# A change to a kernel

A Trainium2 kernel in raw Bass. Each change is traced through the code before it is run; then its result is given, and at the end why.

## The inputs

From the reference program:

~~~python
kernel_name = 'mk_adaln_d1_jaxref_r8_c929d4'
~~~

The reference program's inputs, by name, type and shape:

~~~text
L0_attn_x: float32 [16, 256, 128]
L0_attn_ln1_w: float32 [128]
L0_attn_Wq: float32 [128, 128]
L0_attn_Wk: float32 [128, 128]
L0_attn_Wv: float32 [128, 128]
L0_attn_rel_bias: float32 [32, 16]
L0_attn_scale: float32 [16]
L0_attn_Wo: float32 [128, 128]
L0_attn_ln2_w: float32 [128]
L0_attn_W1: float32 [128, 512]
L0_attn_W2: float32 [512, 128]
L0_ffn_gate_w: float32 [32, 128]
L0_ffn_w1: float32 [32, 128, 96]
L0_ffn_w3: float32 [32, 128, 96]
L0_ffn_w2: float32 [32, 96, 128]
L0_ffn_e_bias: float32 [32]
L0_c: float32 [16, 128]
L0_wmod: float32 [128, 768]
~~~

## The kernel

This version passes the check below. Parts that the changes do not touch are left out, as marked.

~~~python
from contextlib import ExitStack
import math
import numpy as np
import concourse.bass as bass
from concourse import mybir
ALU = mybir.AluOpType
ACT = mybir.ActivationFunctionType
F32 = mybir.dt.float32
BF16 = mybir.dt.bfloat16
I32 = mybir.dt.int32
U32 = mybir.dt.uint32
AX_X = mybir.AxisListType.X
RMAX = bass.bass_isa.ReduceOp.max
P = 128
NB, SEQ, D = 16, 256, 128
TPB = SEQ // P
NT = NB * TPB
H, HD = 16, 8
HID = 512
NBUCKET, MAXDIST = 32, 128
NE, TOPK, INNER = 32, 4, 96
LN_EPS, RMS_EPS, KQ_EPS = 1e-5, 1e-6, 1e-6
MASKED = -1e30
SAFE = -1.0
RL = 3 * P
UNITS = H // 2
HW = SEQ + P
UW = 2 * HW
QH = 4
DW = 144
YROWS = NT * P * TOPK
PARTS = 2
FIRST_PART = 12
NV = PARTS * NE
REGION = max(FIRST_PART, NB - FIRST_PART) * SEQ + P
DUMMY = NV * REGION
XTILES = NT * TOPK + NV
XG = 4
SLOTS = 64
LIVES = YROWS // (SLOTS * P)
YGROUP = 4
PGROUPS = FIRST_PART * TPB * TOPK // YGROUP
XSTEPS = XTILES // XG
GROUP = 4
BUFS = 8
PTILES = [FIRST_PART * TPB * TOPK + NE, (NB - FIRST_PART) * TPB * TOPK + NE]
NPAIR = NB // 2
S_A, S_B = 0, 2
PRE, CTX = 4, 6
def bucket_one_hot():
    out = np.zeros((NBUCKET, RL), np.float32)
    exact = NBUCKET // 2
    for d in range(1, SEQ):
        if d < exact:
            n = d
        else:
            big = np.log(np.float32(d) / np.float32(exact)) / np.float32(np.log(MAXDIST / exact))
            n = min(exact + int(np.float32(big * np.float32(NBUCKET - exact))), NBUCKET - 1)
        out[n, d + P - 1] = 1.0
    return out
def build(nc, x, ln1_w, Wq, Wk, Wv, rel_bias, scale, Wo, ln2_w, W1, W2, gate_w, w1, w3, w2, e_bias, c, wmod,
          onehot, out):
    ctx = ExitStack()
    with ctx:
        def sb(name, shape, dt=F32):
            return ctx.enter_context(nc.sbuf_tensor(name, shape, dt))
        def sem(name):
            return ctx.enter_context(nc.semaphore(name))
        def dram(name, shape):
            return nc.dram_tensor(name, shape, F32, kind="Internal").ap()
# ... lines 71 to 75 left out
        table = nc.dram_tensor("table", (PARTS, 4, P), I32, kind="Internal").ap()
        ident = sb("ident", [P, P])
        identb = sb("identb", [P, P], BF16)
        tri = sb("tri", [P, P], BF16)
# ... lines 80 to 106 left out
        X = sb("X", [P, NT, D])
        YQ = sb("YQ", [P, NT * D + GROUP * TPB * TOPK * DW])
        Y = YQ[:, 0:NT * D].rearrange("p (n d) -> p n d", d=D)
        BIAS = sb("BIAS", [P, UNITS, UW])
# ... lines 111 to 119 left out
        XH = sb("XH", [P, TPB, D])
        early = sb("early", [P, 2 * SEQ + UW])
        hT = [early[:, i * SEQ:(i + 1) * SEQ] for i in range(2)]
        HB = [sb(f"HB{i}", [P, TPB, D]) for i in range(2)]
        ssq = [sb(f"ssq{i}", [P, TPB]) for i in range(2)]
        hsq = sb("hsq", [P, TPB, D])
        QKN = sb("QKN", [P, 2 * TPB * P])
        QKR = sb("QKR", [P, 2 * TPB * P])
        sq = QKR
        RAW = [sb(f"RAW{i}", [P, TPB, 3 * D]) for i in range(2)]
        head_of = sb("head_of", [P, H])
        hmask = sb("hmask", [P, QH])
        QKT = YQ[:, NT * D:]
        QM = [QKT[:, i * (QH + 1) * SEQ:i * (QH + 1) * SEQ + QH * SEQ].rearrange("p (j t) -> p j t", j=QH)
              for i in range(2)]
        KT = [QKT[:, i * (QH + 1) * SEQ + QH * SEQ:(i + 1) * (QH + 1) * SEQ] for i in range(2)]
        VW = H // 4 * 32 + 16
        V = [sb(f"V{i}", [P, TPB, H // 4, VW]) for i in range(2)]
        v_flat = [V[i][:, :, :, :].rearrange("p t g x -> p t (g x)") for i in range(2)]
        NARG = 2 * TPB * H + TPB
# ... lines 140 to 144 left out
        L = [sb(f"L{i}", [P, UW]) for i in range(2)]
        LM = early[:, 2 * SEQ:]
        PR = [sb(f"PR{i}", [P, UW]) for i in range(4)]
        YT = sb("YT", [P, H // 8, SEQ])
        rden = sb("rden", [P, TPB, H])
        yss = sb("yss", [P, NT])
        YN = sb("YN", [P, TPB, D])
        YNT = sb("YNT", [P, SEQ])
# ... lines 153 to 161 left out
        ROWN = TPB * TOPK * DW
        h2_flat = [f[:, i * ROWN:(i + 1) * ROWN] for f, n in ((QKT, 4), (moda_flat, 3), (early, 1)) for i in range(n)]
        ROWS = [f.rearrange("p (t k w) -> p t k w", t=TPB, k=TOPK) for f in h2_flat]
        H2T = [YNT[:, :], YN[:, :, :].rearrange("p t d -> p (t d)")]
        H2E = [m[:, :, :].rearrange("p t d -> p (t d)") for m in (HB[1], hsq)]
        def h2t(b, n):
            return H2E[b] if at(b, 0, 1) else H2T[n % 2]
        XN = [QKN[:, i * SEQ:(i + 1) * SEQ].rearrange("p (t d) -> p t d", t=TPB) for i in range(2)]
# ... lines 170 to 175 left out
        OH = [sb(f"OH{i}", [P, TPB, TOPK, NE], BF16) for i in range(2)]
        OHT = sb("OHT", [P, TPB, TOPK, NE])
# ... lines 178 to 211 left out
        sg = [L[i][:, 0:XG * INNER] for i in range(2)]
        aa = [QKN[:, 0:XG * INNER], QKR[:, 0:XG * INNER]]
        aT = [hid[1][:, 0:2, :].rearrange("p a b -> p (a b)"), YT[:, :, :].rearrange("p a b -> p (a b)")]
        yidx = sb("yidx", [P, SLOTS + YGROUP], I32)
        tag = [sb(f"tag{i}", [P, XG, 2]) for i in range(4)]
        G = [f[:, i * TPB * TOPK * D:(i + 1) * TPB * TOPK * D].rearrange("p (t k d) -> p t k d", t=TPB, k=TOPK)
             for f, n in ((moda_flat, 4), (gates[0].rearrange("p b d -> p (b d)"), 2), (early, 1), (hid_flat[0], 1),
                          (w13, 6), (w2r[:, :, :].rearrange("p e d -> p (e d)"), 2)) for i in range(n)]
        EARLY = 8
        acc = [v_flat[0].rearrange("p t x -> p (t x)")[:, i * SEQ:(i + 1) * SEQ].rearrange(
            "p (t d) -> p t d", t=TPB) for i in range(4)]
        STEPS_M, STEPS_R, STEPS_G = 4, 11, 15
        def summed_on_pe(b):
            return b % 3 != 2
        PS = ctx.enter_context(nc.psum_tensor("PS", [P, 8, 512], F32))
        names = """ld_c ld_wm ident_ready ld_x0 ld_x ld_w ld_wo ld_v ld_b ld_e pool_c pool_s pool_n
# ... lines 228 to 230 left out
            ys_ready yr_ready pool_y xh_ready h_scaled h_ready h_kept xt_done hT_ready qkv_done raw_done sq_done ss_ready rs_done v_ready
            qn_done qkt_done
            qkt_act qkt_dve qk_done l_ready g_max g_in g_dve exp_done pv_done yt_ready o2_done o3_done o4_done
            ynt_ready o5_done y_ready
            c_s m_t m_tev m_hid relu_act w1_scaled m_z z_done
# ... lines 236 to 242 left out
        def at(b, *batches):
            return isinstance(b, int) and b in batches
        def bank(b, n=512, m=0):
            return PS[:, b, m:m + n]
        def pair_of(b, n):
            return [(b, n), (b + 1, n + 1)]
        ROW_BANKS = (0, 4)
        pairs = [pair_of(2 * k, 2 * (k % 2)) for k in range(NPAIR)]
        def scattered(n, batches=NB):
            return 16 * TPB * TOPK * len([b for b in range(batches) if b % BUFS == n])
        def part_of(b):
            return 0 if b < FIRST_PART else 1
        def all_turns(eng, turn, entered=False):
            def pair(k):
                return pairs[k] if 0 <= k < NPAIR else []
            def one(k):
                turn(pair(k), pair(k - 1), pair(k - 2) if k > 2 else [], pair(k + 1), k)
            for k in range(3 if entered else 2, NPAIR + 2):
                one(k)
        def z_bank(b, n, t):
            return bank(CTX + 1, P, SEQ + t * P) if at(b, 0, 1) else bank(3 + 4 * (n % 2), P, t * P)
        def settle(eng):
            eng.sem_inc(s["settled"], 1)
        class Steps:
            def __init__(self, eng, name, start=0, alone=False):
                self.eng, self.sem, self.n, self.at, self.alone = eng, s[name], start, 0, alone
            def __call__(self, ins):
                ins.then_inc(self.sem, 1)
                self.n += 1
                return ins
            def wait(self):
                self.eng.wait_ge(self.sem, self.at + self.n)
                if self.alone:
                    settle(self.eng)
# ... lines 277 to 293 left out
        def mean_var(dve, step, r, mean=mean, var=var, tmp=rstd, st1=st1, st2=st2):
            step.wait()
            step(dve.tensor_tensor(st1[:, r], stats[:, r, 1], stats[:, r, 4], ALU.add))
            step(dve.tensor_tensor(st2[:, r], stats[:, r, 1], stats[:, r, 4], ALU.subtract))
            step(dve.tensor_tensor(tmp[:, r], stats[:, r, 2], stats[:, r, 5], ALU.add))
            step.wait()
            step(dve.tensor_scalar(mean[:, r], st1[:, r], 0.5, None, ALU.mult))
            step(dve.scalar_tensor_tensor(st2[:, r], st2[:, r], 0.25, st2[:, r], ALU.mult, ALU.mult))
            step.wait()
            step(dve.scalar_tensor_tensor(var[:, r], tmp[:, r], 1.0 / D, st2[:, r], ALU.mult, ALU.add))
        def load_many(engine, table, at, top, n=8):
            return nc.values_load_multi_w_load_instructions(
                table[:, bass.ds(at, n)], engines=[engine], min_val=0, max_val=top,
                skip_runtime_bounds_check_because="every entry is clamped where the table is made")[1]
        def row_stats(dve, step, src):
            for n in range(NT):
                last = dve.bn_stats(stats[:, n, :], src[:, n, :])
            step(last)
        def tok(buf, b, t=0, n=1):
            return buf[:, bass.ds(b * TPB + t, n), :]
        def tok1(buf, b, t):
            return tok(buf, b, t).rearrange("p a d -> p (a d)")
        @block.sync
        def _(sp):
# ... lines 318 to 332 left out
            def rows_of_mod(first, n):
                return bass.AP(mod_rows.tensor, first * 6 * D, [[0, P], [6 * D, n], [1, 2 * D]])
            sp.dma_start(moda[:, 0:4, :, :].rearrange("p b m d -> p b (m d)"), rows_of_mod(0, 4)).then_inc(s["ld_moda0"], 16)
            sp.wait_ge(s["wr_dist"], 16)
            def replicate(j):
                sp.dma_start(dist_rep[j::QH, :, :].rearrange("h p l -> p h l"),
                             bass.AP(dist_row.tensor, j * RL, [[0, P], [QH * RL, QH], [1, RL]])
                             ).then_inc(s[f"rep_dist{j}"], 16)
            def skew(j):
                sp.wait_ge(s[f"rep_dist{j}"], 16)
                heads = BIAS[:, 2 * j:2 * j + 2, :].rearrange("p u (i w) -> p (u i) w", w=HW)
                for first, w in ((0, SEQ), (SEQ, P)):
                    src = bass.AP(dist_rep.tensor, j * P * RL + P, [[RL - 1, P], [QH * P * RL, QH], [1, w]])
                    sp.dma_start(heads[:, :, first:first + w], src).then_inc(s[f"ld_bias{j}"], 16)
# ... lines 347 to 365 left out
            sp.dma_start(bass.AP(xs.tensor, (REGION - P) * DW, [[DW, P], [REGION * DW, NV], [1, DW]]),
                         pad_row[:, :].unsqueeze(1).to_broadcast([P, NV, DW])).then_inc(s["zero_done"], 16)
            sp.dma_start(xs[DUMMY:DUMMY + P, :], pad_row[:, :]).then_inc(s["zero_done"], 16)
            sp.wait_ge(s["md_pe"], 1)
# ... lines 370 to 378 left out
            def zero_behind(first):
                for row in load_many(mybir.EngineType.SP, pads, first, DUMMY):
                    sp.dma_start(xs[bass.ds(row, P), :], pad_row[:, :]).then_inc(s["pad_done"], 16)
            def table_out(part):
                sp.wait_ge(s["t_ready"], part + 1)
                sp.dma_start(table[part].rearrange("j p -> p j"), tv[:, part, :], allow_slow_non_contiguous=True).then_inc(s["wr_t"], 16)
            def table_in(part):
                sp.wait_ge(s["wr_t"], 16 * (part + 1))
                n = 3 if part else 4
                sp.dma_start(treg[0:1, part:part + 2 * n - 1:2, :], table[part:part + 1, 0:n, :]).then_inc(s["ld_t"], 16)
                if part:
                    g = slice(PGROUPS, SLOTS * LIVES // YGROUP)
                    sp.dma_start(treg[0:1, 6, g], table[part:part + 1, 3, g]).then_inc(s["ld_t"], 16)
# ... lines 392 to 399 left out
            def rows_at(i):
                return load_many(mybir.EngineType.SP, rows_of, i * XG, DUMMY)
            def load_pair(rows, buf):
                for j in range(2 * XG):
                    sp.dma_start(xg[buf + j // XG][:, j % XG, :],
                                 xs[bass.ds(rows[j], P), :]).then_inc(s[f"x_rows{buf + j // XG}"], 16)
# ... lines 406 to 411 left out
            def load_four(i):
                for pair in range(2):
                    rows = rows_at(i + 2 * pair + 4)
                    sp.wait_ge(s["xt_ev"], i + 2 * pair + 2 + 2)
                    load_pair(rows, 2 * pair)
# ... lines 417 to 442 left out
        def _(pool):
# ... lines 444 to 482 left out
            STEPS_N = 13
            Y_STEPS, STATS_STEPS = 14, 20
            def scale_h(b, par):
                pool.wait_ge(s["xh_ready"], b + 1)
                settle(pool)
                pool.tensor_tensor(HB[par][:, :, :], XH[:, :, :], moda[:, bass.ds(b, 1), 1, :].to_broadcast([P, TPB, D]),
                                   ALU.mult).then_inc(s["h_scaled"], 1)
            def shift_h(b, par):
                pool.wait_ge(s["h_scaled"], b + 1)
                settle(pool)
                pool.tensor_tensor(HB[par][:, :, :], HB[par][:, :, :],
                                   moda[:, bass.ds(b, 1), 0, :].to_broadcast([P, TPB, D]), ALU.add).then_inc(s["h_ready"], 1)
            def keep_h(b, par):
                pool.wait_ge(s["h_ready"], b + 1)
                settle(pool)
                pool.tensor_copy(tok(Y, b, 0, TPB), HB[par][:, :, :]).then_inc(s["h_kept"], 1)
            def h_rows(b, par):
                if b >= 2:
                    pool.wait_ge(s["hT_ready"], b - 1)
                    settle(pool)
                scale_h(b, par)
                shift_h(b, par)
                keep_h(b, par)
            def squares(b, par):
                pool.wait_ge(s["raw_done"], b + 1)
                settle(pool)
                qk = RAW[par][:, :, 0:2 * D].rearrange("p t (q d) -> p t q d", q=2)
                pool.tensor_tensor(sq[:, :].rearrange("p (q t d) -> p t q d", q=2, t=TPB), qk, qk,
                                   ALU.mult).then_inc(s["sq_done"], 1)
            def norms(b, hb=None, par=None):
# ... lines 513 to 518 left out
                step(pool.tensor_tensor(arg[:, 0:nqk].rearrange("p (q t h) -> p q t h", q=2, t=TPB),
                                        nt1[:, 0:nqk].rearrange("p (q t h) -> p q t h", q=2, t=TPB),
                                        em[:, :].unsqueeze(1).unsqueeze(3).to_broadcast([P, 2, TPB, H]), ALU.add))
                step.wait()
                step(pool.tensor_scalar(rs[:, :].bitcast(I32), arg[:, :].bitcast(I32), -0.5, float(0x5f3759df),
# ... lines 524 to 545 left out
            def values(b, par):
                pool.wait_ge(s["rs_done"], b + 1)
                if not at(b, 0):
                    pool.wait_ge(s["pv_done"], (b - 1) * 4 + 2)
                settle(pool)
                for t in range(TPB):
                    last = pool.tensor_scalar(V[par][:, t, :, 0:4 * 32].rearrange("p g (c s) -> p c g s", s=32)[:, :, :, 0:HD],
                                              RAW[par][:, t, 2 * D:3 * D].rearrange("p (c g d) -> p c g d", c=QH, g=QH),
                                              rs[:, nqk + t:nqk + t + 1], None, ALU.mult)
                last.then_inc(s["v_ready"], 1)
            def row_max(b, units, guarded):
                for u in units if guarded else ():
                    pool.wait_ge(s["g_in"], b * UNITS + u + 1)
                    settle(pool)
                    pool.partition_all_reduce(LM[:, :], L[u % 2][:, :], P, RMAX).then_inc(s["g_max"], 1)
# ... lines 561 to 653 left out
            def attention(guarded):
                sequence(0, 0, guarded)
                with pool.Fori(0, 5) as two:
                    b = two * 2 + 1
                    sequence(b, 1, guarded)
                    sequence(b + 1, 0, guarded)
                for left in range(4, -1, -1):
                    sequence(NB - 1 - left, left % 2 ^ 1, guarded, left)
# ... lines 662 to 665 left out
            def scatter(g):
                for j in range(BUFS):
                    b = g * BUFS + j
                    pool.wait_ge(s["pos_ready"], b + 1)
                    pool.wait_ge(s["h2_copies"], b + 1)
                    settle(pool)
                    for t in range(TPB):
                        for k in range(TOPK):
                            pool.indirect_dma_start(
                                out=xs, out_offset=bass.IndirectOffsetOnAxis(
                                    ap=posi[j][:, t * TOPK + k:t * TOPK + k + 1], axis=0),
                                in_=ROWS[j][:, t, k, :], in_offset=None).then_inc(s[f"scat{j}"], 16)
# ... lines 678 to 689 left out
                        for j in range(YGROUP):
                            n = (half * groups + q) * YGROUP + j
                            pool.indirect_dma_start(
                                out=ys, out_offset=bass.IndirectOffsetOnAxis(ap=yidx[:, n:n + 1], axis=0),
                                in_=YQ[:, n * D:(n + 1) * D], in_offset=None).then_inc(s[f"yst{n // 16}"], 16)
            pool.wait_ge(s["ld_t"], 16)
            passes_of = treg[0:1, 6, :]
            for life in range(LIVES):
                y_rows(life)
        @block.scalar
        def _(act):
            xv = x.rearrange("b (t p) d -> p (b t) d", p=P)
            act.dma_start(X[:, 0:8, :], xv[:, 0:8, :]).then_inc(s["ld_x0"], 16)
            act.sem_inc(s["exp_done"], 2)
            act.wait_ge(s["ld_c"], 16)
            act.activation(cth[:, :], csb[:, :], ACT.Tanh, scale=0.5).then_inc(s["sc_act"], 1)
            for i in range(1, 4):
                act.dma_start(X[:, i * 8:(i + 1) * 8, :], xv[:, i * 8:(i + 1) * 8, :]).then_inc(s["ld_x"], 16)
            def make_hT(b, par):
                act.wait_ge(s["xt_done"], b + 1)
                if not at(b, 0, 1):
                    act.wait_ge(s["qkv_done"], b - 1)
                act.activation(hT[par][:, :], bank(CTX, SEQ), ACT.Copy)
                for t in range(TPB):
                    last = act.activation(hsq[:, t, :], HB[par][:, t, :], ACT.Square, accum_out=ssq[par][:, t:t + 1])
                last.then_inc(s["hT_ready"], 1)
            def raw(b, par):
                act.wait_ge(s["qkv_done"], b + 1)
                act.activation(RAW[par][:, :, :], PS[:, PRE:PRE + TPB, 0:3 * D], ACT.Copy).then_inc(s["raw_done"], 1)
            def qk_heads(b, par):
                act.wait_ge(s["qkt_done"], 2 * b + 1)
                act.activation(KT[par], bank(PRE, SEQ, SEQ), ACT.Copy)
                for j in range(2):
                    last = act.activation(QM[par][:, j, 0:SEQ - 1], bank(PRE, SEQ - 1, 1), ACT.Identity,
                                          scale=hmask[:, j:j + 1])
                last.then_inc(s["qkt_act"], 1)
            def exp(b, u):
                act.wait_ge(s["l_ready"], b * UNITS + u + 1 + 2)
                if u % 2 == 0:
                    act.wait_ge(s["pv_done"], b * 4 + u // 2 + 1)
                act.activation(PR[u % 4][:, :], L[u % 2][:, :], ACT.Exp).then_inc(s["exp_done"], 1)
            def context(b, half):
                act.wait_ge(s["pv_done"], b * 4 + 2 * half + 2 + 2)
                if half == 0 and not at(b, 0):
                    act.wait_ge(s["o2_done"], b)
                v = bank(CTX + half, SEQ)
                act.activation(YT[:, half, 1:SEQ], v[:, 0:SEQ - 1], ACT.Copy)
                act.activation(YT[:, half, 0:1], v[:, SEQ - 1:SEQ], ACT.Copy).then_inc(s["yt_ready"], 1)
            def yn_T(b):
                act.wait_ge(s["o4_done"], b + 1)
                act.activation(YNT[:, :], bank(CTX + 1, SEQ), ACT.Copy).then_inc(s["ynt_ready"], 1)
            def y_squares(b, dust):
                act.wait_ge(s["y_ready"], b + 1)
                for t in range(TPB):
                    c_ = b * TPB + t
                    last = act.activation(dust[:, t * D:(t + 1) * D], tok1(Y, b, t), ACT.Square, accum_out=yss[:, c_:c_ + 1])
                last.then_inc(s["ys_ready"], 1)
            def m_evac(b, n, at_=0):
                act.wait_ge(s["m_t"], b + 1)
                act.activation(mT[n % 2], bank(at_, SEQ), ACT.Copy).then_inc(s["m_tev"], 1)
            def relu(b, n, at_=1):
                act.wait_ge(s["m_hid"], b + 1)
                act.activation(hid[n % 2][:, :, :].rearrange("p (a c) t -> p a (c t)", a=2), PS[:, at_:at_ + 2, :],
                               ACT.Relu).then_inc(s["relu_act"], 1)
            def normal(b, n, k):
                act.wait_ge(s["ln_ready"], k + 1)
                for t in range(TPB):
                    c_ = (n % 2) * TPB + t
                    last = act.activation(XN[n % 2][:, t, :], tok1(X, b, t), ACT.Identity, bias=nmr_g[:, c_:c_ + 1],
                                          scale=rstd_g[:, c_:c_ + 1])
                last.then_inc(s["xn_ready"], 1)
            def modulated(b, n, at_=4):
                act.wait_ge(s["r_t"], b + 1)
                act.activation(h2t(b, n), bank(at_, SEQ), ACT.Identity, bias=modT[:, 0, b:b + 1], scale=modT[:, 1, b:b + 1]
                               ).then_inc(s["r_tev"], 1)
            def scored(b, n):
                act.wait_ge(s["r_lg"], b + 1)
                if b >= BUFS:
                    act.wait_ge(s[f"scat{b % BUFS}"], scattered(b % BUFS, b))
                act.activation(th[n % 2][:, :, :].rearrange("p t e -> p (t e)"), bank(5, TPB * NE),
                               ACT.Tanh, scale=0.5).then_inc(s["r_th"], 1)
            def routed(b, n):
                modulated(b, n)
                scored(b, n)
            def copies(b, n, at_=4):
                act.wait_ge(s["r_bk"], b + 1)
                act.activation(ROWS[b % BUFS][:, :, :, 0:D], bank(at_, SEQ).rearrange("p (t d) -> p t d", t=TPB).unsqueeze(2)
                               .to_broadcast([P, TPB, TOPK, D]), ACT.Copy)
                act.activation(ROWS[b % BUFS][:, :, :, D + 1], place_no[:, bass.ds(b * TPB * TOPK, TPB * TOPK)]
                               .rearrange("p (t k) -> p t k", t=TPB), ACT.Copy).then_inc(s["h2_copies"], 1)
            def sequence(b, par, first=False, left=NB):
                exp(b, 0)
# ... lines 782 to 786 left out
                else:
                    act.wait_ge(s["ys_ready"], GROUP)
                    relu(1 - left, 1 - left, PRE)
                exp(b, 2)
                exp(b, 3)
                if left >= 1:
                    qk_heads(b + 1, 1 - par)
                else:
                    act.wait_ge(s["qkt_done"], 2 * NB)
                    normal(0, 0, 0)
                exp(b, 4)
# ... lines 798 to 815 left out
            act.wait_ge(s["mt_pe"], 1)
            act.activation(modT[:, :, :].rearrange("p m b -> p (m b)"), bank(0, 2 * NB), ACT.Copy)
            make_hT(0, 0)
            raw(0, 0)
# ... lines 820 to 858 left out
            yn_T(NB - 1)
            act.activation(LM, zero[:, :].to_broadcast([P, UW]), ACT.Copy)
            m_evac(3, 3)
            routed(1, 1)
# ... lines 863 to 868 left out
            def silu(i, par):
                act.wait_ge(s["gu_pe"], i + 1)
                act.wait_ge(s["a_dve"], i + 1)
                act.activation(sg[par].rearrange("p (a b i) -> p a b i", a=2, b=2),
                               PS[:, 2 + 2 * par:4 + 2 * par, 0:4 * INNER]
                               .rearrange("p a (b g i) -> p a b g i", b=2, g=2)[:, :, :, 0, :],
                               ACT.Silu).then_inc(s["sg_act"], 1)
            def a_T(i, par):
                act.wait_ge(s["at_pe"], i + 1)
                act.wait_ge(s["y_pe"], i + 1)
                act.activation(aT[par][0:INNER, :], PS[0:INNER, 2 + 2 * par, :], ACT.Copy).then_inc(s["at_act"], 1)
            act.sem_inc(s["at_act"], 2)
            def rows_ev(i, par):
                act.wait_ge(s["xt_pe"], i + 1)
                act.activation(xgT[par], bank(par), ACT.Copy).then_inc(s["xg_ev"], 1)
            def clear(n):
                if n < SLOTS // XG * LIVES:
# ... lines 886 to 889 left out
                    if n >= SLOTS // XG and m % 16 == 0:
                        act.wait_ge(s[f"yst{m // 16}"], 16 * 16)
                    act.activation(YQ[:, m * D:(m + XG) * D], zero[:, :].to_broadcast([P, XG * D]), ACT.Copy)
                    act.activation(yidx[:, m:m + XG].bitcast(F32), zero[:, :].to_broadcast([P, XG]), ACT.Copy
                                   ).then_inc(s["yz"], 1)
                elif n < XSTEPS:
                    act.sem_inc(s["yz"], 1)
            def step(i):
                if i + 1 < XSTEPS:
                    silu(i + 1, (i + 1) % 2)
                if i + 2 < XSTEPS:
                    rows_ev(i + 2, i % 2)
                a_T(i, i % 2)
                clear(i + 2)
# ... lines 904 to 918 left out
        def _(pe):
            pe.sem_inc(s["pv_done"], 2)
            pe.wait_ge(s["ident_ready"], 1)
            pe.wait_ge(s["sc_dve"], 1)
            pe.transpose(bank(0, NB), cth[:, :], ident[0:NB, 0:NB]).then_inc(s["sc_pe"], 1)
            pe.wait_ge(s["sc_dve"], 2)
            pe.wait_ge(s["ld_wm"], 16)
# ... lines 926 to 929 left out
            pe.wait_ge(s["ld_w"], 16 * 5)
            pe.transpose(bank(4, NE), gate[:, :], ident[0:NE, 0:NE]).then_inc(s["gt_pe"], 1)
            pe.wait_ge(s["md_dve"], 1)
            for j in range(2):
                last = pe.transpose(bank(0, NB, j * NB), mrow[:, 3 + j, :], ident[0:NB, 0:NB])
            last.then_inc(s["mt_pe"], 1)
            pe.wait_ge(s["gt_dve"], 1)
            def h_T(b, par):
                pe.wait_ge(s["h_ready"], b + 1)
                if not at(b, 0):
                    pe.wait_ge(s["hT_ready"], b)
                if not at(b, 0, 1, 2):
                    pe.wait_ge(s["yt_ready"], 2 * (b - 3) + 1)
                for t in range(TPB):
                    last = pe.transpose(bank(CTX, P, t * P), HB[par][:, t, :], ident[:, :])
                last.then_inc(s["xt_done"], 1)
            def qkv(b, par):
                pe.wait_ge(s["hT_ready"], b + 1)
                if at(b, 1):
                    pe.wait_ge(s["raw_done"], 1)
                elif not at(b, 0):
                    pe.wait_ge(s["qkt_act"], b - 1)
                    pe.wait_ge(s["qkt_dve"], b - 1)
                for t in range(TPB):
                    last = pe.matmul(bank(PRE + t, 3 * D), hT[par][:, t * P:(t + 1) * P], wqkv[:, :], start=True, stop=True)
                last.then_inc(s["qkv_done"], 1)
            def qk_T(b, raws):
                pe.wait_ge(s["qn_done"], b + 1)
                pe.wait_ge(s["raw_done"], raws)
                for qk in range(2):
                    for t in range(TPB):
                        last = pe.transpose(bank(PRE, P, qk * SEQ + t * P), QKN[:, (qk * TPB + t) * P:(qk * TPB + t + 1) * P],
                                            ident[:, :])
                last.then_inc(s["qkt_done"], 1)
                for t in range(TPB):
                    last = pe.transpose(bank(PRE + 1, P, t * P), QKN[:, t * P:(t + 1) * P], ident[:, :])
                last.then_inc(s["qkt_done"], 1)
            def pair(b, par, j):
                if j == 0:
                    pe.wait_ge(s["qkt_act"], b + 1)
                if j == 2:
                    pe.wait_ge(s["qkt_dve"], b + 1)
                for half in range(2):
                    pe.wait_ge(s["l_ready"], b * UNITS + 2 * j + half + 1)
                    for quad in range(2 * half, 2 * half + 2):
                        r = slice(quad * QH * HD, (quad + 1) * QH * HD)
                        pe.matmul(bank(S_A + quad, SEQ), KT[par][r, 0:P], QM[par][r, j, :], start=True, stop=True)
                    for quad in range(2 * half, 2 * half + 2):
                        r = slice(quad * QH * HD, (quad + 1) * QH * HD)
                        last = pe.matmul(bank(S_A + quad, P, SEQ), KT[par][r, P:SEQ], QM[par][r, j, P:SEQ],
                                         start=True, stop=True)
                    last.then_inc(s["qk_done"], 1)
            def products(b, par, g, h_done=None):
                pe.wait_ge(s["exp_done"], b * UNITS + 2 * g + 2 + 2)
                if g == 0:
                    pe.wait_ge(s["v_ready"], b + 1)
                    pe.wait_ge(s["hT_ready"], h_done)
                    if not at(b, 0):
                        pe.wait_ge(s["yt_ready"], 2 * b - 1)
                if g == 2 and not at(b, 0):
                    pe.wait_ge(s["y_ready"], b)
                dst = bank(CTX + g // 2, SEQ)
                first = g * VW - (g % 2) * 16
                for j in range(4):
                    pr = PR[(2 * g + j // 2) % 4]
                    o = dst[32 * j:32 * j + 32, :]
                    pe.matmul(o, v_flat[par][:, 0, first + 32 * j:first + 32 * j + 32], pr[:, (j % 2) * HW:(j % 2) * HW + SEQ],
# ... lines 997 to 1003 left out
            def ctx_T(b, heads=None):
                pe.wait_ge(s["yt_ready"], 2 * b + 2)
                if heads is not None:
                    pe.wait_ge(s["qkt_act"], heads)
                    pe.wait_ge(s["qkt_dve"], heads)
                for t in range(TPB):
                    for g in range(H // 8):
                        last = pe.transpose(bank(PRE + t, P, g * P), YT[:, g, t * P:(t + 1) * P], ident[:, :])
                last.then_inc(s["o2_done"], 1)
            def yn_T(b):
                pe.wait_ge(s["o3_done"], b + 1)
                for t in range(TPB):
                    last = pe.transpose(bank(CTX + 1, P, t * P), YN[:, t, :], ident[:, :])
                last.then_inc(s["o4_done"], 1)
            def y_out(b):
                pe.wait_ge(s["ynt_ready"], b + 1)
                for t in range(TPB):
                    last = pe.matmul(bank(CTX + 1, P, SEQ + t * P), YNT[:, t * P:(t + 1) * P], wo[:, :], start=True, stop=True)
                last.then_inc(s["o5_done"], 1)
            def m_transposes(b, n, at_=0):
                pe.wait_ge(s["y_ready"], b + 1)
                if b % 2 == 0 and b >= 4:
                    pe.wait_ge(s["h2_copies"], b - 3)
                for t in range(TPB):
                    last = pe.transpose(bank(at_, P, t * P), tok1(Y, b, t), ident[:, :])
                last.then_inc(s["m_t"], 1)
            def hidden(b, n, at_=1):
                pe.wait_ge(s["m_tev"], b + 1)
                for ch in range(HID // P):
                    last = pe.matmul(bank(at_ + ch // 2, SEQ, (ch % 2) * SEQ), w1s[:, ch * P:(ch + 1) * P],
                                     mT[n % 2], start=True, stop=True)
                last.then_inc(s["m_hid"], 1)
            def mlp_out(b, n):
                pe.wait_ge(s["relu_act"], b + 1)
                if at(b, 3):
                    pe.wait_ge(s["y_ready"], NB)
                if not at(b, 0):
                    pe.wait_ge(s["z_done"], b)
                for t in range(TPB):
                    for ch in range(HID // P):
                        last = pe.matmul(z_bank(b, n, t), hid[n % 2][:, ch, t * P:(t + 1) * P], w2s[:, ch, :],
                                         start=(ch == 0), stop=(ch == HID // P - 1))
                last.then_inc(s["m_z"], 1)
            def row_transposes(b, n, copied, at_=4):
                pe.wait_ge(s["xn_ready"], b + 1)
                if copied > 0:
                    pe.wait_ge(s["h2_copies"], copied)
                for t in range(TPB):
                    last = pe.transpose(bank(at_, P, t * P), XN[n % 2][:, t, :], ident[:, :])
                last.then_inc(s["r_t"], 1)
            def scores(b, n, at_=4):
                pe.wait_ge(s["r_tev"], b + 1)
                if b > 0:
                    pe.wait_ge(s["r_th"], b)
                for t in range(TPB):
                    last = pe.matmul(bank(5, NE, t * NE), h2t(b, n)[:, t * P:(t + 1) * P], gateT[:, :],
                                     start=True, stop=True)
                last.then_inc(s["r_lg"], 1)
                for t in range(TPB):
                    last = pe.transpose(bank(at_, P, t * P), h2t(b, n)[:, t * P:(t + 1) * P], ident[:, :])
                last.then_inc(s["r_bk"], 1)
            def sequence(b, par, first=False, left=NB):
# ... lines 1066 to 1104 left out
                if left in (1, 2):
                    hidden(2 - left, 2 - left, PRE)
                if left == 0:
                    scores(0, 0)
# ... lines 1109 to 1123 left out
            def count(at, left, right, start=False):
                for k in range(TOPK):
                    last = pe.matmul(bank(6, NE, at * NE), left[:, :], right[:, k, :], start=start and k == 0, stop=True,
                                     skip_group_check=True)
                return last
            def all_before(n, half):
                count(2 * half, rest, OH[n % 2][:, 0, :, :])
                return count(2 * half, onesb, OH[n % 2][:, 1, :, :])
            def ranks(b, n):
                half = part_of(b)
                pe.wait_ge(s["r_mask"], b + 1)
                if b > 0:
                    all_before(n + 1, part_of(b - 1))
                if b not in (0, FIRST_PART):
                    count(2 * half + 1, rest, OH[(n + 1) % 2][:, 1, :, :])
                count(2 * half, tri, OH[n % 2][:, 0, :, :], start=at(b, 0))
                count(2 * half + 1, onesb, OH[n % 2][:, 0, :, :])
                count(2 * half + 1, tri, OH[n % 2][:, 1, :, :]).then_inc(s["r_rank"], 1)
# ... lines 1142 to 1186 left out
            def rows_T(i, buf, turn):
                pe.wait_ge(s[f"x_rows{buf}"], 16 * XG * (turn + 1))
                for j in range(XG):
                    last = pe.transpose(bank(buf % 2, P, j * P), xg[buf][:, j, 0:P], ident[:, :])
                last.then_inc(s["xt_pe"], 1)
            def gate_up(i, par, experts):
                pe.wait_ge(s["xg_ev"], i + 1)
                pe.wait_ge(s["at_act"], i + 1)
                settle(pe)
                for j, e in enumerate(experts):
                    last = pe.matmul(bank(2 + 2 * par + j // 2, 2 * INNER, (j % 2) * 2 * INNER),
                                     xgT[par][:, j * P:(j + 1) * P], w13[:, bass.ds(e * (2 * INNER), 2 * INNER)],
                                     start=True, stop=True)
                last.then_inc(s["gu_pe"], 1)
            def a_T(i, par):
                pe.wait_ge(s["a_dve"], i + 1 + 2)
                for j in range(XG):
                    last = pe.transpose(PS[0:INNER, 2 + 2 * par, j * P:(j + 1) * P], aa[par][:, j * INNER:(j + 1) * INNER],
                                        ident[:, :])
                last.then_inc(s["at_pe"], 1)
            def down(i, par, experts):
                pe.wait_ge(s["at_act"], i + 1 + 2)
                pe.wait_ge(s["y_ev"], i * XG + XG)
                settle(pe)
                for j, e in enumerate(experts):
                    last = pe.matmul(bank(6 + par, P, j * P), aT[par][0:INNER, j * P:(j + 1) * P], w2f[:, bass.ds(e * D, D)],
                                     start=True, stop=True)
                last.then_inc(s["y_pe"], 1)
            pe.sem_inc(s["y_pe"], 2)
            def experts(i, n):
                return load_many(mybir.EngineType.PE, e_of, i * XG, NE - 1, n * XG)
# ... lines 1218 to 1252 left out
            for b in range(NB):
                if summed_on_pe(b):
# ... lines 1255 to 1257 left out
                    for k in range(TOPK):
                        last = pe.matmul(bank(n % 4, SEQ), ident[:, :], G[b][:, :, k, :], start=(k == 0), stop=(k == TOPK - 1))
                    last.then_inc(s["ks_pe"], 1)
                    n += 1
        @block.vector
        def _(dve):
# ... lines 1264 to 1269 left out
            def layer_stats(first, n):
                for i in range(first, first + n):
                    last = dve.bn_stats(stats[:, i, :], X[:, i, :])
                st(last)
# ... lines 1274 to 1282 left out
                st.wait()
                st(dve.scalar_tensor_tensor(var[:, r], rstd[:, r], 1.0 / D, st2[:, r], ALU.mult, ALU.add))
                st.wait()
                st(dve.tensor_scalar(var[:, r], var[:, r], LN_EPS, None, ALU.add))
                st.wait()
                rsqrt(dve, st, rstd[:, r], var[:, r], st1[:, r], st2[:, r])
                st.wait()
            nqk = 2 * TPB * H
            def x_hat(b):
                if not at(b, 0):
                    dve.wait_ge(s["h_scaled"], b)
                for t in range(TPB):
                    last = dve.tensor_scalar(XH[:, t, :], tok1(X, b, t), mean[:, bass.ds(b * TPB + t, 1)],
                                              rstd[:, bass.ds(b * TPB + t, 1)], ALU.subtract, ALU.mult)
                last.then_inc(s["xh_ready"], 1)
            def sums(b, par):
                dve.wait_ge(s["sq_done"], b + 1)
                dve.tensor_reduce(nt1[:, 0:nqk], sq[:, :].rearrange("p (n d) -> p n d", d=HD), AX_X, ALU.add)
                dve.tensor_scalar(arg[:, nqk:], ssq[par][:, :], 1.0 / D, RMS_EPS, ALU.mult, ALU.add
                                  ).then_inc(s["ss_ready"], 1)
            def normalize_qk(b, par):
                dve.wait_ge(s["rs_done"], b + 1)
                for t in range(TPB):
                    last = dve.tensor_tensor(
                        QKN[:, :].rearrange("p (q t h d) -> p q t h d", q=2, t=TPB, h=H)[:, :, t, :, :],
                        RAW[par][:, t, 0:2 * D].rearrange("p (q h d) -> p q h d", q=2, h=H),
                        rs[:, 0:nqk].rearrange("p (q t h) -> p q t h", q=2, t=TPB)[:, :, t, :].unsqueeze(3)
                        .to_broadcast([P, 2, H, HD]), ALU.mult)
                last.then_inc(s["qn_done"], 1)
            def q_heads(b, par):
                dve.wait_ge(s["qkt_done"], 2 * b + 2)
                dve.tensor_tensor(QM[par][:, 2:QH, 0:SEQ - 1],
                                  bank(PRE + 1, SEQ - 1, 1).unsqueeze(1).to_broadcast([P, QH - 2, SEQ - 1]),
                                  hmask[:, 2:QH].unsqueeze(2).to_broadcast([P, QH - 2, SEQ - 1]), ALU.mult
                                  ).then_inc(s["qkt_dve"], 1)
            def plus_bias(b, u):
                dve.wait_ge(s["qk_done"], b * UNITS + u + 1)
                dve.wait_ge(s["exp_done"], b * UNITS + u + 1)
                at = S_A if u % 2 == 0 else S_B
                return dve.tensor_tensor(L[u % 2][:, :].rearrange("p (j w) -> p j w", j=2), PS[:, at:at + 2, 0:HW],
                                         BIAS[:, u, :].rearrange("p (j w) -> p j w", j=2), ALU.add)
            def add_guarded(b, u):
                plus_bias(b, u).then_inc(s["g_in"], 1)
                dve.wait_ge(s["g_max"], b * UNITS + u + 1)
                m = LM[:, :].rearrange("p (j w) -> p j w", j=2)
                v = L[u % 2][:, :].rearrange("p (j w) -> p j w", j=2)
                dve.tensor_tensor(m[:, :, P:SEQ], m[:, :, P:SEQ], m[:, :, SEQ:], ALU.max).then_inc(s["g_dve"], 1)
                dve.wait_ge(s["g_dve"], b * UNITS + u + 1)
                dve.tensor_tensor(v[:, :, 0:SEQ], v[:, :, 0:SEQ], m[:, :, 0:SEQ], ALU.subtract)
                dve.tensor_tensor(v[:, :, SEQ:], v[:, :, SEQ:], m[:, :, P:SEQ], ALU.subtract).then_inc(s["l_ready"], 1)
            def add_pair(b, j, guarded):
                for u in (2 * j, 2 * j + 1):
                    if guarded:
                        add_guarded(b, u)
                    else:
                        plus_bias(b, u).then_inc(s["l_ready"], 1)
            def normalize(b):
                dve.wait_ge(s["o2_done"], b + 1)
                v = PS[:, PRE:PRE + TPB, 0:H * 16].rearrange("p t (h s) -> p t h s", s=16)
                dve.reciprocal(rden[:, :, :], v[:, :, :, HD]).then_inc(s["c_s"], 1)
                dve.wait_ge(s["c_s"], b + 1)
                dve.tensor_tensor(YN[:, :, :].rearrange("p t (h d) -> p t h d", d=HD), v[:, :, :, 0:HD],
                                  rden[:, :, :].unsqueeze(3).to_broadcast([P, TPB, H, HD]), ALU.mult).then_inc(s["o3_done"], 1)
            def y_rows(b):
                dve.wait_ge(s["o5_done"], b + 1)
                dve.wait_ge(s["h_kept"], b + 1)
                dve.tensor_tensor(tok(Y, b, 0, TPB), bank(CTX + 1, SEQ, SEQ).rearrange("p (t d) -> p t d", t=TPB),
                                  tok(Y, b, 0, TPB), ALU.add).then_inc(s["y_ready"], 1)
            def zero_bias(j):
                dve.wait_ge(s[f"ld_bias{j}"], 32)
                dve.memset(BIAS[:, 2 * j:2 * j + 2, :].rearrange("p u (i w) -> p u i w", w=P)[:, :, 1:6:3, P - 1], 0.0)
                dve.memset(BIAS[:, 2 * j:2 * j + 2, :].rearrange("p u (i w) -> p u i w", w=P)[:, :, 2:6:3, P - 1], 0.0
                           ).then_inc(s["bias0"], 1)
                dve.wait_ge(s["bias0"], j + 1)
            def mlp_out(b, n, j):
# ... lines 1358 to 1369 left out
                dve.wait_ge(s["z_done"], b + 1 + 1)
                step(dve.tensor_tensor(zt[:, :, :], zt[:, :, :], gates[0][:, bass.ds(b, 1), :].to_broadcast([P, TPB, D]),
                                       ALU.mult))
                step.wait()
# ... lines 1374 to 1443 left out
            dve.wait_ge(s["ident_ready"], 1)
            st(dve.tensor_reduce(head_of[:, :], ident[:, :].rearrange("p (h d) -> p h d", h=H), AX_X, ALU.add))
            st.wait()
            st(dve.tensor_reduce(hmask[:, :], head_of[:, :].rearrange("p (c j) -> p j c", j=QH), AX_X, ALU.add))
            st.wait()
            st(dve.tensor_scalar(hmask[:, :], hmask[:, :], srep[:, 0:1], None, ALU.mult))
# ... lines 1450 to 1465 left out
            st.wait()
            st(dve.tensor_scalar(flagf[0:1, 3:4], flagf[0:1, 3:4], SAFE, -1.0, ALU.is_le, ALU.mult))
            st.wait()
            dve.tensor_scalar(flagi[0:1, 0:1], flagf[0:1, 3:4], 1.0, None, ALU.add).then_inc(s["flag_ready"], 1)
# ... lines 1470 to 1476 left out
            st(dve.tensor_tensor(arg[:, 0:nqk].rearrange("p (q t h) -> p q t h", q=2, t=TPB),
                                 nt1[:, 0:nqk].rearrange("p (q t h) -> p q t h", q=2, t=TPB),
                                 em[:, :].unsqueeze(1).unsqueeze(3).to_broadcast([P, 2, TPB, H]), ALU.add))
            st.wait()
            rsqrt(dve, st, rs[:, :], arg[:, :], nt1[:, :], nt2[:, :])
# ... lines 1482 to 1490 left out
            def attention(guarded):
                st.n = entered
                sequence(0, 0, guarded, first=True)
                with dve.Fori(0, 5) as two:
                    b = two * 2 + 1
                    sequence(b, 1, guarded)
                    sequence(b + 1, 0, guarded)
                dve.wait_ge(s["ld_v"], 16 * 5)
                dve.tensor_scalar(w1s[:, :], w1s[:, :], ln2[:, 0:1], None, ALU.mult).then_inc(s["w1_scaled"], 1)
                for left in range(4, -1, -1):
                    sequence(NB - 1 - left, left % 2 ^ 1, guarded, left=left)
# ... lines 1502 to 1526 left out
            def pick(b, j):
# ... lines 1528 to 1531 left out
                step.wait()
                step(dve.tensor_tensor(sel[:, :, :], score[:, :, :], ebias[:, :].unsqueeze(1).to_broadcast([P, TPB, NE]), ALU.add))
                step.wait()
                for t in range(TPB):
# ... lines 1536 to 1546 left out
                dve.tensor_tensor(OH[j % 2][:, :, :, :].rearrange("p t k e -> p (t k) e"),
                                  iota_v[:, half * NE:(half + 1) * NE].unsqueeze(1).to_broadcast([P, TPB * TOPK, NE]),
                                  ids.unsqueeze(2).to_broadcast([P, TPB * TOPK, NE]), ALU.is_equal
                                  ).then_inc(s["r_mask"], 1)
                dve.wait_ge(s["r_mask"], b + 1)
                step(dve.tensor_tensor(OHT[:, :, :, :], OH[j % 2][:, :, :, :],
                                       score[:, :, :].unsqueeze(2).to_broadcast([P, TPB, TOPK, NE]), ALU.mult))
                step.wait()
                step(dve.tensor_reduce(rk[:, :], oht, AX_X, ALU.add))
# ... lines 1556 to 1560 left out
                dve.tensor_tensor(ROWS[b % BUFS][:, :, :, D],
                                  rk[:, :].rearrange("p (t k) -> p t k", t=TPB),
                                  wsum[:, :].unsqueeze(2).to_broadcast([P, TPB, TOPK]), ALU.mult)
                assert step.n == STEPS_R - 2, step.n
            def place(b, j):
# ... lines 1566 to 1568 left out
                step(dve.tensor_tensor(OHT[:, :, :, :], OH[j % 2][:, :, :, :],
                                       bank(6, TPB * NE, part_of(b) * TPB * NE).rearrange("p (t e) -> p t e", t=TPB).unsqueeze(2)
                                       .to_broadcast([P, TPB, TOPK, NE]), ALU.mult))
                step.wait()
                step(dve.tensor_reduce(rk[:, :], oht, AX_X, ALU.add))
# ... lines 1574 to 1580 left out
            def counted(p):
                st(dve.tensor_copy(cnt[:, :], bank(6, NE, p * TPB * NE)))
# ... lines 1583 to 1664 left out
            def rows_ev(i, buf, first=False):
                dve.wait_ge(s["xt_pe"], i + 1)
                if not first:
                    dve.wait_ge(s["y_ev"], i * XG - XG)
                dve.tensor_copy(tag[buf][:, :, :], xg[buf][:, :, D:D + 2]).then_inc(s["xt_ev"], 1)
            def act_mul(i, par):
                dve.wait_ge(s["sg_act"], i + 1)
                dve.tensor_tensor(aa[par].rearrange("p (a b i) -> p a b i", a=2, b=2),
                                  sg[par].rearrange("p (a b i) -> p a b i", a=2, b=2),
                                  PS[:, 2 + 2 * par:4 + 2 * par, 0:4 * INNER]
                                  .rearrange("p a (b g i) -> p a b g i", b=2, g=2)[:, :, :, 1, :],
                                  ALU.mult).then_inc(s["a_dve"], 1)
            def y_evac(i, par, buf):
                slots = load_many(mybir.EngineType.DVE, slots_of, i * XG, SLOTS, XG)
                dve.wait_ge(s["y_pe"], i + 1 + 2)
                dve.wait_ge(s["yz"], i + 1)
                for k in range(XG):
                    dve.wait_ge(s["y_ev"], i * XG + (2 * XG + k))
                    settle(dve)
                    to = YQ[:, bass.ds(slots[k] * D, D)]
                    dve.scalar_tensor_tensor(to, bank(6 + par, D, k * D), tag[buf][:, k, 0:1], to, ALU.mult, ALU.add)
                    at_ = yidx[:, bass.ds(slots[k], 1)]
                    dve.tensor_tensor(at_, at_, tag[buf][:, k, 1:2], ALU.add).then_inc(s["y_ev"], 1)
            def step(i, n, left=XSTEPS):
                if left >= 1:
                    act_mul(i + 1, (n + 1) % 2)
                if left >= 2:
                    rows_ev(i + 2, (n + 2) % 4, first=at(i, 0, 1))
                if not at(i, 0):
                    y_evac(i - 1, (n + 1) % 2, (n + 3) % 4)
# ... lines 1695 to 1715 left out
            for b in range(NB):
                o = acc[b % 4]
                if summed_on_pe(b):
                    dve.wait_ge(s["ks_pe"], n + 1)
                    dve.tensor_tensor(o, bank(n % 4, SEQ).rearrange("p (t d) -> p t d", t=TPB),
                                      gates[1][:, b:b + 1, :].to_broadcast([P, TPB, D]), ALU.mult).then_inc(s["acc_s"], 1)
                    n += 1
                    dve.wait_ge(s["acc_s"], n)
                else:
# ... lines 1725 to 1729 left out
                    dve.wait_ge(s["sum_s"], 3 * m + 2)
                    dve.tensor_tensor(o, o, gates[1][:, b:b + 1, :].to_broadcast([P, TPB, D]), ALU.mult).then_inc(s["sum_s"], 1)
                    m += 1
                    dve.wait_ge(s["sum_s"], 3 * m)
                dve.tensor_tensor(tok(X, b, 0, TPB), tok(X, b, 0, TPB), o, ALU.add).then_inc(s["acc_ready"], 1)
NAMES = ["x", "ln1_w", "Wq", "Wk", "Wv", "rel_bias", "scale", "Wo", "ln2_w", "W1", "W2", "gate_w", "w1", "w3", "w2",
         "e_bias", "c", "wmod"]
def kernel(L0_attn_x, L0_attn_ln1_w, L0_attn_Wq, L0_attn_Wk, L0_attn_Wv, L0_attn_rel_bias, L0_attn_scale,
# ... lines 1738 to 1746 left out
    for name, value in zip(NAMES + ["onehot"], values):
        a = np.ascontiguousarray(value)
        arrays[f"in_{name}"] = a
        args.append(nc.dram_tensor(f"in_{name}", a.shape, mybir.dt.from_np(a.dtype), kind="ExternalInput").ap())
    out = nc.dram_tensor("out", (NB, SEQ, D), F32, kind="ExternalOutput").ap()
# ... lines 1752 to 1755 left out
~~~

## The check

Each version is built for the chip and then run in the instruction-level simulator with its race detector on. The run must end, and the outputs must be finite and agree with the reference within bounds. A version can fail by a data race, a semaphore race, a deadlock, NaN or inf, wrong values, a read of memory that it has not written, or a refusal by the build. The simulator fills memory that was never written with NaN and refuses most reads of bytes that still belong to an earlier tile. The race detector takes semaphore waits and drains, with what follows from them, as order. Queue order serves between TensorE's matmuls and transposes, except in the row-tile case below; on another engine it does not order a compute instruction's write after an earlier compute instruction's read, whatever the distance. It also counts as data races, when nothing orders them, two engines on one PSUM bank and 32-partition quadrant, reads included; two matmuls from different row tiles of one tiling mode into one bank and quadrant; and two Pool instructions in which different Q7 cores both read or both write the same 16 partitions, the cores being counted from each operand's start partition. A wait on an engine's compute instruction covers its earlier compute instructions. Most reads of SBUF or PSUM bytes last written under another tensor's name are refused, padding included.

## Change 1, to the kernel above

~~~diff
--- before.py
+++ after.py
@@ -21,7 +21,7 @@
 NE, TOPK, INNER = 32, 4, 96
 LN_EPS, RMS_EPS, KQ_EPS = 1e-5, 1e-6, 1e-6
 MASKED = -1e30
-SAFE = -1.0
+SAFE = 80.0
 RL = 3 * P
 UNITS = H // 2
 HW = SEQ + P
@@ -717,8 +717,9 @@
                 act.wait_ge(s["qkv_done"], b + 1)
                 act.activation(RAW[par][:, :, :], PS[:, PRE:PRE + TPB, 0:3 * D], ACT.Copy).then_inc(s["raw_done"], 1)
             def qk_heads(b, par):
-                act.wait_ge(s["qkt_done"], 2 * b + 1)
-                act.activation(KT[par], bank(PRE, SEQ, SEQ), ACT.Copy)
+                act.wait_ge(s["qkt_done"], 2 * b + 2)
+                act.activation(KT[par], bank(PRE + 1, SEQ), ACT.Copy)
+                act.wait_ge(s["qkt_dve"], b + 1)
                 for j in range(2):
                     last = act.activation(QM[par][:, j, 0:SEQ - 1], bank(PRE, SEQ - 1, 1), ACT.Identity,
                                           scale=hmask[:, j:j + 1])
@@ -958,12 +959,9 @@
                 pe.wait_ge(s["raw_done"], raws)
                 for qk in range(2):
                     for t in range(TPB):
-                        last = pe.transpose(bank(PRE, P, qk * SEQ + t * P), QKN[:, (qk * TPB + t) * P:(qk * TPB + t + 1) * P],
+                        last = pe.transpose(bank(PRE + qk, P, t * P), QKN[:, (qk * TPB + t) * P:(qk * TPB + t + 1) * P],
                                             ident[:, :])
-                last.then_inc(s["qkt_done"], 1)
-                for t in range(TPB):
-                    last = pe.transpose(bank(PRE + 1, P, t * P), QKN[:, t * P:(t + 1) * P], ident[:, :])
-                last.then_inc(s["qkt_done"], 1)
+                    last.then_inc(s["qkt_done"], 1)
             def pair(b, par, j):
                 if j == 0:
                     pe.wait_ge(s["qkt_act"], b + 1)
@@ -1310,9 +1308,9 @@
                         .to_broadcast([P, 2, H, HD]), ALU.mult)
                 last.then_inc(s["qn_done"], 1)
             def q_heads(b, par):
-                dve.wait_ge(s["qkt_done"], 2 * b + 2)
+                dve.wait_ge(s["qkt_done"], 2 * b + 1)
                 dve.tensor_tensor(QM[par][:, 2:QH, 0:SEQ - 1],
-                                  bank(PRE + 1, SEQ - 1, 1).unsqueeze(1).to_broadcast([P, QH - 2, SEQ - 1]),
+                                  bank(PRE, SEQ - 1, 1).unsqueeze(1).to_broadcast([P, QH - 2, SEQ - 1]),
                                   hmask[:, 2:QH].unsqueeze(2).to_broadcast([P, QH - 2, SEQ - 1]), ALU.mult
                                   ).then_inc(s["qkt_dve"], 1)
             def plus_bias(b, u):
~~~

### Trace

1. Hunks in order.
 - Constant: `SAFE` goes from -1.0 to 80.0. It is read in the `flagf`/`flagi` test.
 - ACT `qk_heads`: the first wait becomes `qkt_done` ≥ 2b+2. `KT[par]` comes from `bank(PRE + 1, SEQ)`. A wait `qkt_dve` ≥ b+1 is added before the two `QM` copies out of bank PRE.
 - PE `qk_T`: the target is `bank(PRE + qk, P, t * P)`, with one increment of `qkt_done` per `qk`. The second copy of q in PRE+1 is gone.
 - DVE `q_heads`: the wait becomes 2b+1 and the source becomes bank PRE.

2. The flag. `flagf[0:1, 3:4]` becomes (value ≤ SAFE) times -1, and `flagi` is that plus 1. A value ≤ 80 gives 0; anything else gives 1. At -1.0 a non-negative bound always gave 1. At 80.0 a moderate bound gives 0, so the path with `guarded` false may now run. The line that computes the bound and the branch itself are left out. Both meanings of `attention(guarded)` need to hold.

3. Does the unguarded path keep the semaphore counts? `add_guarded` increments `l_ready` once per unit, on its last subtract. The other arm increments it once per unit on `plus_bias`. `g_in`, `g_max` and `g_dve` appear only in `add_guarded` and in `row_max`, whose loop is `for u in units if guarded else ()`. So neither DVE nor Pool waits for the other there, and `l_ready` grows by 8 per batch either way.

4. Is L protected on that path? For b=0, u=2, `plus_bias` waits `exp_done` ≥ 3. With the initial `act.sem_inc(s["exp_done"], 2)` that is exp(0,0), the reader of `L[0]`. For b=7, u=5 the wait is 62, so 60 exps are done, the last being (7,3), which read `L[1]`. For b=15, u=7 the wait is 128, so 126 are done, through (15,5). `exp` waits `l_ready` ≥ b*8+u+3, an offset of 2 matching the PE wait of b*8+2j+half+1. PE overwrites S banks 0-1 or 2-3 only after the DVE read from two units back, and in the unguarded arm that read is the instruction that increments. Closed by the `l_ready` wait in `pair`.

5. Are the values the same without the max? The last query column, 255, takes its bias from `zero_bias`. With w=128, blocks 1 and 4 give columns 255 and 639, and blocks 2 and 5 give 383 and 767, so the masked column is 0 in both key blocks of both heads. Provided that column of QM is zero (its fill is not printed), exp gives 1 everywhere, the same uniform average as with the max removed. Masked entries at -1e30 give 0. If the bound covers the logits, e^80 is about 5.5e34, and 256 terms make 1.4e37, below the fp32 maximum. `normalize` divides by the summed column, so the missing factor cancels.

6. Does anything read LM where the unguarded path never wrote it? `early[:, 2*SEQ:]` is later used by `ROWS[7]` and by G. ACT runs `act.activation(LM, zero[:, :].to_broadcast([P, UW]), ACT.Copy)` after the attention on either path, under the same tensor. That line closes it.

7. PE `qk_T`. For qk=0, t=0,1 the writes are bank 4 columns 0:256 from QKN columns 0:256 (q); increment to 2b+1. For qk=1 they are bank 5 columns 0:256 from QKN columns 256:512 (k); increment to 2b+2. Each batch still adds 2: 2 after b=0, 16 after b=7, 32 after b=15. ACT's left=0 wait `2 * NB` is 32, so it is met and still means every transpose of QKN is done before `normal` writes XN over it.

8. Do the readers take the right data? KT reads bank 5 columns 0:256, which is k. ACT's QM rows j=0,1 and DVE's rows j=2,3 both read bank 4 columns 1:256, which is q. The shapes [P,255] and [P,2,255] are unchanged, and DVE has a single PSUM input beside SBUF `hmask`. Legal.

9. PSUM collisions. DVE starts on bank 4 at 2b+1 while PE writes bank 5: different banks. ACT starts on bank 5 at 2b+2, when PE has finished there, while DVE may still read bank 4: again different. ACT then moves to bank 4, where DVE might still be reading. `act.wait_ge(s["qkt_dve"], b + 1)` sits before those reads, and DVE's increment is on its only read. The Trainium skill's PSUM page counts ACT against DVE on one bank as a collision even for two reads, and this wait separates them.

10. Next writers of banks 4 and 5. `ctx_T` waits both `qkt_act` and `qkt_dve` at `heads`; `qkv` waits both at b-1. ACT's increment is now behind DVE's, so it implies more than before. No printed wait names `qkt_dve` alone to free bank 5; `pair` with j=2 uses it for QM. Earlier contents (RAW data) are covered by `raw_done` ≥ raws, as both banks were written behind that wait already.

11. Does DVE's weaker wait expose QKN? The wait of 2b+2 also showed that the k transposes had finished reading QKN. Now 2b+1 leaves them possibly running when DVE goes on, and `normalize_qk(b+1)` rewrites QKN. `rs_done` for b+1 rests on `qkv(b+1)`, which may precede `qk_T(b)` on PE, so it does not serve. A `plus_bias(b, 0)` in between does: it waits `qk_done` ≥ 8b+1, and `pair(b, par, 0)` waits `qkt_act` ≥ b+1, which ACT gives only after `qkt_done` ≥ 2b+2. For b=0 that is the chain 2 → qkt_act 1 → qk_done 1. The DVE `sequence` is left out, but `normalize_qk(b+1)` needs only to follow the first unit of batch b. From b=2 on, a y-row of b-2 also covers it, since `ctx_T` waits the heads before `o5_done`.

12. QM and KT reuse. QM of parity b%2 was last read by `pair(b-2, ...)`, earlier on PE than the transpose carrying 2b+1. The Trainium skill's TensorE page states that matmuls complete in program order, so the earlier wait value still covers those reads. KT has the later wait, 2b+2.

13. Could the new ACT wait close a cycle? ACT runs exp(b,3), then `qk_heads(b+1)`, then exp(b,4). It now needs DVE's `q_heads(b+1)`. DVE can do units 4 and 5 of batch b first: their waits are 8b+5 and 8b+6, met by exp(b,2) and exp(b,3). Unit 6 waits 8b+7, which needs exp(b,4), behind the new wait. So a cycle exists if DVE issues `q_heads(b+1)` after unit 6. Its place is in the left-out `sequence`. PE has no such trouble while `qk_T(b+1)` stands before the pair that needs exp(b,4); ACT already waited for it there. `q_heads` is ready at the same moment as the ACT heads, so a place before the last pair is plausible, but no printed line shows it.

14. Weighing. Bank layout, counts, shapes and values close on printed lines. The riskiest new access is ACT's read of bank 4 beside DVE's, closed by `act.wait_ge(s["qkt_dve"], b + 1)`. The QKN rewrite is closed through `qk_done` given a bias add in between. What remains is a possible deadlock through the unseen DVE order, and the unprinted bound behind the newly enabled unguarded path. No printed line shows a fault, so the forecast is a pass, with deadlock as the main alternative.

Verdict before the run: it passes the check (chance of passing: 79 in 100).

### Result

The version passed the check. It also gave the right result on a Trainium2 chip.

## Why change 1 passed

A near version failed with a data race:

~~~text
PsumBankConflict: PSUM bank conflict (core 0): Activation READ(PS) and the earlier DVE READ(PS) both use PSUM bank 4, partitions 0-31, and nothing orders them: the earlier instruction is DVE instruction #96 and engine Activation is only synchronized with DVE instructions through #93.
Prior Instruction I-10401 : DVE TensorTensor wait:S[qkt_done]>=2 out=[dt.float32@YQ_set+4608:[[8704, 128], [256, 2], [1, 255]]] in=[dt.float32@PS_set+2049:[[4096, 128], [0, 2], [1, 255]], dt.float32@hmask_set+2:[[4, 128], [1, 2], [0, 255]]] op=AluOpType.mult  update:S[qkt_dve]++1
[cut]
~~~

From that version to this one:

~~~diff
--- before.py
+++ after.py
@@ -22,5 +22,5 @@
 LN_EPS, RMS_EPS, KQ_EPS = 1e-5, 1e-6, 1e-6
 MASKED = -1e30
-SAFE = -1.0
+SAFE = 80.0
 RL = 3 * P
 UNITS = H // 2
@@ -718,6 +718,7 @@
                 act.activation(RAW[par][:, :, :], PS[:, PRE:PRE + TPB, 0:3 * D], ACT.Copy).then_inc(s["raw_done"], 1)
             def qk_heads(b, par):
-                act.wait_ge(s["qkt_done"], 2 * b + 1)
-                act.activation(KT[par], bank(PRE, SEQ, SEQ), ACT.Copy)
+                act.wait_ge(s["qkt_done"], 2 * b + 2)
+                act.activation(KT[par], bank(PRE + 1, SEQ), ACT.Copy)
+                act.wait_ge(s["qkt_dve"], b + 1)
                 for j in range(2):
                     last = act.activation(QM[par][:, j, 0:SEQ - 1], bank(PRE, SEQ - 1, 1), ACT.Identity,
@@ -959,7 +960,7 @@
                 for qk in range(2):
                     for t in range(TPB):
-                        last = pe.transpose(bank(PRE, P, qk * SEQ + t * P), QKN[:, (qk * TPB + t) * P:(qk * TPB + t + 1) * P],
+                        last = pe.transpose(bank(PRE + qk, P, t * P), QKN[:, (qk * TPB + t) * P:(qk * TPB + t + 1) * P],
                                             ident[:, :])
-                last.then_inc(s["qkt_done"], 2)
+                    last.then_inc(s["qkt_done"], 1)
             def pair(b, par, j):
                 if j == 0:
@@ -1308,5 +1309,5 @@
                 last.then_inc(s["qn_done"], 1)
             def q_heads(b, par):
-                dve.wait_ge(s["qkt_done"], 2 * b + 2)
+                dve.wait_ge(s["qkt_done"], 2 * b + 1)
                 dve.tensor_tensor(QM[par][:, 2:QH, 0:SEQ - 1],
                                   bank(PRE, SEQ - 1, 1).unsqueeze(1).to_broadcast([P, QH - 2, SEQ - 1]),
~~~

The easiest break was ACT and DVE reading q in bank 4 at once. The old kernel avoided it with a second copy of q: ACT read `bank(PRE, ...)`, DVE `bank(PRE + 1, ...)`. Here k goes to bank 5, and both engines read q from bank 4. DVE may start at 2b+1; ACT first copies k from bank 5 after 2b+2. Only then, behind `act.wait_ge(s["qkt_dve"], b + 1)`, does it read bank 4. That count sits on DVE's only read of q in bank 4, so the two reads are ordered.

The near version put q and k both in bank 4, raised `qkt_done` by 2 at once, and had no such wait. Its message names DVE's `TensorTensor` with `wait:S[qkt_done]>=2`, its [1, 255] read of PS and its update of `qkt_dve`: that is `q_heads` at b=0. The Activation read is likely `qk_heads`; the cut message does not print it. Splitting q and k without the wait is not run.

The deciding rule is in the check and in the message, and the Trainium skill's PSUM page agrees: two engines on one bank and quadrant collide, reads included, and on the chip colliding readers mostly get wrong data. The chip run of this version gave the right result.

The trace in hindsight. Step 9 decided it: it found the shared bank 4 and the wait that orders the two reads. The counts recheck, among them 60 exps before (7,5), 126 before (15,7), and `qkt_done` reaching 32. Step 11 leaned on the left-out DVE order and on `heads`, which may be None in `ctx_T`; step 12 leaned on the left-out PE order. Step 13 left open whether `q_heads(b+1)` comes before unit 6 on DVE; the pass settles that no such cycle is met. The pass also settles that whichever attention path the flag chose is within bounds, but not which path ran: the bound and branch are not printed.

To carry over. When a change drops a duplicate PSUM copy so that ScalarE and VectorE read the same bank and quadrant, check that one engine's read is ordered after the other's last read there, as here by a wait on the semaphore that the other's read raises, since two reads also collide; then check that the new wait closes no cycle.
